# A change to a kernel

A Trainium2 kernel in Tile for eight cores. Each change is traced through the code before it is run; then its result is given, and at the end why.

## The inputs

From the reference program:

~~~python
kernel_name = 'mk_adj_preln_d1_adj_r2_c908dc'
_drawn_inputs = setup_float32
def setup_float32(seed: int=0):
    np.random.seed(seed)
    _w = jnp.asarray
    def _rec_inputs():
        import jax
        import jax.numpy as jnp
        _gk = jax.random.key(0)
        x = -8.776e-05 + 1 * jax.random.normal(jax.random.fold_in(_gk, 1), (10000, 128), jnp.float32)
        _a = jax.random.bernoulli(jax.random.fold_in(_gk, 2), 0.0002, (10000, 10000))
        _a = jnp.logical_or(_a, jnp.eye(10000, dtype=bool))
        _af = _a.astype(jnp.float32)
        _af = _af * jax.random.uniform(jax.random.fold_in(_gk, 3), (10000, 10000), jnp.float32, 0.05, 1)
        adj = _af
        return (x, adj)
    x, adj = _rec_inputs()
    def _L0_gnn_setup():
        import jax, jax.numpy as jnp
        import numpy as np
        N_USER = 10000
        N_ITEM = 10000
        HID = 128
        key = jax.random.key(0)
        k1, k2, k3, k4, k5, k6, k7 = jax.random.split(key, 7)
        scale = 1.0 / np.sqrt(HID)
        return {'user_feat': jax.random.normal(k1, (N_USER, HID), dtype=jnp.float32), 'item_feat': jax.random.normal(k2, (N_ITEM, HID), dtype=jnp.float32), 'adj': jax.random.uniform(k3, (N_USER, N_ITEM), dtype=jnp.float32), 'W_item': jax.random.uniform(k4, (HID, HID), dtype=jnp.float32, minval=-scale, maxval=scale), 'b_item': jax.random.uniform(k5, (HID,), dtype=jnp.float32, minval=-scale, maxval=scale), 'W_user': jax.random.uniform(k6, (HID, HID), dtype=jnp.float32, minval=-scale, maxval=scale), 'b_user': jax.random.uniform(k7, (HID,), dtype=jnp.float32, minval=-scale, maxval=scale)}
    _L0_gnn_all = _L0_gnn_setup()
    _L0_gnn_in = {k: v for k, v in _L0_gnn_all.items() if k in ('item_feat', 'W_item', 'b_item', 'W_user', 'b_user')}
    del _L0_gnn_all
    return {'x': x, 'adj': adj, 'L0_gnn_item_feat': _L0_gnn_in['item_feat'], 'L0_gnn_W_item': _L0_gnn_in['W_item'], 'L0_gnn_b_item': _L0_gnn_in['b_item'], 'L0_gnn_W_user': _L0_gnn_in['W_user'], 'L0_gnn_b_user': _L0_gnn_in['b_user']}
def setup_float32(seed=0):
    import zlib
    import numpy as np
    out = dict(_drawn_inputs(seed))
    spreads = {}
    factors = {}
    for name, (base, spread) in spreads.items():
        noise = np.random.default_rng([zlib.crc32(name.encode()), seed]).standard_normal(out[name].shape)
        drawn = base * np.exp(spread * noise) if base else spread * noise
        out[name] = jnp.asarray(drawn.astype(out[name].dtype))
    for name, factor in factors.items():
        out[name] = (out[name] * factor).astype(out[name].dtype)
    return out
def setup_inputs():
    return {k: jnp.asarray(v).astype(jnp.bfloat16) for k, v in setup_float32(0).items()}
~~~

## The kernel

This version passes the check below.

~~~python
from concourse import bass, mybir, masks
from concourse.libnrt import CoreAddress, get_dma_mask_from_physical
from concourse.replica_groups import logical_to_physical_core_id
BF = mybir.dt.bfloat16
F32 = mybir.dt.float32
U32 = mybir.dt.uint32
AF = mybir.ActivationFunctionType
OP = mybir.AluOpType
GROUP = [list(range(8))]
P = 128
R = 1250
NT = 10
NQ = 40
HQ = 20
def input_shard_spec():
    rows = (("core_a", "core_b", "hbm"), None)
    return {"adj": rows, "x": rows}
def peer(arm, rank):
    phys = logical_to_physical_core_id(arm.logical - arm.logical % 8 + rank, arm.node_id_4)
    to = CoreAddress.from_physical(phys)
    same = phys == arm.pa.phys
    return to, (0xFFFF if same else get_dma_mask_from_physical(arm.pa.phys, phys))
def kernel(tc, ins, outs):
    nc = tc.nc
    adj, x, out = ins["adj"], ins["x"], outs[0]
    feat = ins["L0_gnn_item_feat"]
    pid = nc.scalar.partition_id()
    q0 = nc.s_assert_within(nc.scalar.snap(5 * pid - (pid // 7)), 0, 34,
                            skip_runtime_bounds_check_because="partition_id is in range(8)")
    with (
        tc.sbuf_pool(name="const", bufs=1) as cp,
        tc.sbuf_pool(name="nat", bufs=6) as natp,
        tc.sbuf_pool(name="tr", bufs=6) as trp,
        tc.sbuf_pool(name="wk", bufs=2) as wk,
        tc.psum_pool(name="ps", bufs=2) as psp,
        tc.psum_pool(name="pso", bufs=3) as pso,
    ):
        fl = cp.tile([P, 12, P], BF, name="fl")
        nc.gpsimd.memset(fl[:, 10:12, :], 0.0)
        for a in range(4):
            src = feat[bass.ds(q0 * 64 + 2500 * a, 320), :].rearrange("(q c e) f -> c q (e f)", q=5, c=32, e=2)
            nc.scalar.dma_start(out=fl[32 * a:32 * a + 32, 0:10, :].rearrange("p (q e) f -> p q (e f)", e=2), in_=src)
        for a in range(4):
            nc.scalar.dma_start(
                out=fl[32 * a:32 * a + 2, 10:12, :].rearrange("p e f -> p (e f)"),
                in_=feat[2500 * a + 2496:2500 * a + 2500, :].rearrange("(c e) f -> c (e f)", e=2),
            )
        wi = cp.tile([P, P], BF, name="wi")
        wu = cp.tile([P, P], BF, name="wu")
        bias = cp.tile([P, 2, P], BF, name="bias")
        nc.gpsimd.memset(bias[:], 0.0)
        nc.sync.dma_start(out=wi[:], in_=ins["L0_gnn_W_item"][:, :])
        nc.sync.dma_start(out=wu[:], in_=ins["L0_gnn_W_user"][:, :])
        nc.sync.dma_start(out=bias[0:1, 0, :], in_=ins["L0_gnn_b_item"][:].rearrange("(o f) -> o f", o=1))
        nc.sync.dma_start(out=bias[0:1, 1, :], in_=ins["L0_gnn_b_user"][:].rearrange("(o f) -> o f", o=1))
        xs = cp.tile([P, NT, P], BF, name="xs")
        nc.gpsimd.memset(xs[:, 8:10, :], 0.0)
        ident = cp.tile([P, P], BF, name="ident")
        masks.make_identity(nc, ident[:])
        ones = cp.tile([P, P], BF, name="ones")
        nc.gpsimd.memset(ones[:], 0.0)
        nc.gpsimd.memset(ones[0:1, :], 1.0)
        tmask = cp.tile([P, 4, 32], BF, name="tmask")
        nc.gpsimd.memset(tmask[:], 0.0)
        nc.gpsimd.memset(tmask[0:1, :, 0:2], 1.0)
        eps = cp.tile([P, 1], F32, name="eps")
        nc.gpsimd.memset(eps[:], 1e-5)
        wT = cp.tile([P, 2, P], BF, name="wT")
        pw = psp.tile([P, 4, P], BF, name="ptr")
        nc.tensor.transpose(pw[:, 0, :], wi[:], ident[:])
        nc.tensor.transpose(pw[:, 1, :], wu[:], ident[:])
        nc.vector.tensor_copy(wT[:], pw[:, 0:2, :])
        hl = cp.tile([P, 12, P], BF, name="hl")
        fT = cp.tile([P, 12, P], BF, name="fT")
        for g in range(3):
            pt = psp.tile([P, 4, P], BF, name="ptr")
            for k in range(4):
                nc.tensor.transpose(pt[:, k, :], fl[:, 4 * g + k, :], ident[:])
            nc.vector.tensor_copy(fT[:, 4 * g:4 * g + 4, :], pt[:])
        for g in range(3):
            ph = psp.tile([P, 4, P], F32, name="ph")
            for k in range(4):
                u = 4 * g + k
                lb = tmask[:].rearrange("o a c -> o (a c)") if u >= 10 else ones[:]
                nc.tensor.matmul(ph[:, k, :], lhsT=lb, rhs=bias[:, 0, :], start=True, stop=False)
                nc.tensor.matmul(ph[:, k, :], lhsT=fT[:, u, :], rhs=wT[:, 0, :], start=False, stop=True)
            nc.scalar.copy(hl[:, 4 * g:4 * g + 4, :], ph[:])
        hs = cp.tile([P, 8, 10 * P], BF, name="hs")
        every = cp.tile([P, 7, 5, 2 * P], BF, name="every")
        osb = cp.tile([P, NT, P], BF, name="osb")
        def hblk(q, e):
            if q == 39:
                return hl[:, 10 + e, :]
            r, i = (q // 5, q % 5) if q < 35 else (7, q - 34)
            return hs[:, r, (2 * i + e) * P:(2 * i + e + 1) * P]
        with tc.collective(replica_groups=GROUP, shared_outs=[hs[:], every[:]], sems=6) as cc:
            for arm in tc.SwitchCoreId([mybir.EngineType.Pool], n=128):
                me = arm.logical % 8
                far_mask, near, far = 0, [], []
                src = hl[:, 0:10, :].rearrange("p u f -> p (u f)")
                for r in range(8):
                    to, m = peer(arm, r)
                    d = bass.Dst(hs[:, me, :], rid=to.rid, pnc=to.pnc, write_sem=cc.sems[0].sem)
                    if m == 0xFFFF:
                        near.append(d)
                    else:
                        far.append(d)
                        far_mask = m
                cc.remote_dma_fused([
                    bass.RemoteDMATransfer(dma_engine_mask=0xFFFF ^ far_mask, srcs=[src], dsts=near),
                    bass.RemoteDMATransfer(dma_engine_mask=far_mask, srcs=[src], dsts=far),
                ])
            cc.wait_inc(cc.sems[0], 64, acquire=[hs[:]])
            nc.sync.dma_start(out=xs[:, 0:8, :].rearrange("p (s e) f -> p s (e f)", e=2),
                              in_=x[0:1024, :].rearrange("(s p e) f -> p s (e f)", p=P, e=2))
            nc.sync.dma_start(out=xs[0:113, 8:10, :].rearrange("p e f -> p (e f)"),
                              in_=x[1024:1250, :].rearrange("(p e) f -> p (e f)", e=2))
            uT = cp.tile([P, NT, P], BF, name="uT")
            st = cp.tile([P, NT, 6], F32, name="st")
            mv = cp.tile([P, NT, 2], F32, name="mv")
            for t in range(NT):
                nc.vector.bn_stats(st[:, t, :], xs[:, t, :])
            for t in range(NT):
                nc.vector.bn_aggr(mv[:, t, :], st[:, t, :])
            rstd = cp.tile([P, NT], F32, name="rstd")
            nc.scalar.activation(rstd[:], mv[:, :, 1], AF.Sqrt, bias=eps[:], scale=1.0)
            nc.vector.reciprocal(rstd[:], rstd[:])
            un = cp.tile([P, NT, P], BF, name="un")
            for t in range(NT):
                nc.vector.tensor_scalar(un[:, t, :], xs[:, t, :], mv[:, t, 0:1], rstd[:, t:t + 1], OP.subtract, OP.mult)
            for t0 in range(0, NT, 4):
                n = min(4, NT - t0)
                pt = psp.tile([P, 4, P], BF, name="ptr")
                for k in range(n):
                    nc.tensor.transpose(pt[:, k, :], un[:, t0 + k, :], ident[:])
                nc.scalar.activation(uT[:, t0:t0 + n, :], pt[:, 0:n, :], AF.Relu)
            for t in range(NT):
                s, eo = t // 2, t % 2
                rows = adj[256 * s:256 * s + 256, :] if s < 4 else adj[1024:1250, :]
                rows = rows.rearrange("(m e) j -> e m j", e=2)[eo]
                po = pso.tile([P, P], F32, name="po")
                nc.tensor.matmul(po[:], lhsT=ones[:], rhs=bias[:, 1, :], start=True, stop=False)
                nc.tensor.matmul(po[:], lhsT=uT[:, t, :], rhs=wT[:, 1, :], start=False, stop=False)
                for hf in range(2):
                    nat = natp.tile([P, 4, 64 * HQ], BF, name="nat")
                    w = 1280 if hf == 0 else 1220
                    if hf == 1:
                        nc.gpsimd.memset(nat[:, :, 1220:1280], 0.0)
                    if s == 4:
                        nc.gpsimd.memset(nat[:, 3, 0:w], 0.0)
                    for a in range(4):
                        c0 = 2500 * a + 1280 * hf
                        nb = 4 if s < 4 else 3
                        nc.sync.dma_start(
                            out=nat[32 * a:32 * a + 32, 0:nb, 0:w],
                            in_=rows[0:32 * nb, c0:c0 + w].rearrange("(b r) j -> r b j", r=32))
                        if s == 4:
                            nc.sync.dma_start(out=nat[32 * a:32 * a + 17, 3, 0:w], in_=rows[96:113, c0:c0 + w])
                    tr = trp.tile([P, HQ, 4, 64], BF, name="tr")
                    nc.vector.transpose(
                        tr[:].bitcast(U32).rearrange("p q b r -> p b q r"),
                        nat[:].bitcast(U32).rearrange("p b (q r) -> p b q r", r=32))
                    for ql in range(HQ):
                        q = hf * HQ + ql
                        trv = tr[:, ql, :, :].rearrange("p b (r e) -> p (b r) e", e=2)
                        for e in range(2):
                            nc.tensor.matmul(po[:], lhsT=trv[:, :, e], rhs=hblk(q, e), start=False,
                                             stop=(q == NQ - 1 and e == 1))
                rl = wk.tile([P, P], F32, name="rl")
                nc.scalar.activation(rl[:], po[:], AF.Relu)
                nc.gpsimd.tensor_tensor(osb[:, t, :], rl[:], xs[:, t, :], OP.add)
                if eo == 1:
                    sem = cc.sems[1 + s]
                    for arm in tc.SwitchCoreId([mybir.EngineType.Pool], n=128):
                        me = arm.logical % 8
                        if me == 0:
                            total = sum(bin(peer(arm, r)[1]).count("1") for r in range(1, 8))
                            cc.wait_inc(sem, total, acquire=[every[:, :, s, :]])
                        else:
                            to, m = peer(arm, 0)
                            cc.remote_dma(every[:, me - 1, s, :], osb[:, t - 1:t + 1, :].rearrange("p e f -> p (e f)"),
                                          remote_sem=sem, pid=to.pnc, routing_id=to.rid, dma_engine_mask=m)
                    n = P if s < 4 else 113
                    nr = 2 * n
                    r0 = 256 * s
                    nc.scalar.dma_start(
                        out=out[r0:r0 + nr, :].rearrange("(p e) f -> p (e f)", e=2),
                        in_=osb[0:n, t - 1:t + 1, :].rearrange("p e f -> p (e f)"), cond=pid < 1)
                    dst = out[R:, :].rearrange("(k i) f -> i k f", k=7)[r0:r0 + nr]
                    nc.scalar.dma_start(
                        out=dst.rearrange("(p e) k f -> p k (e f)", e=2),
                        in_=every[0:n, :, s, :], cond=pid < 1)
~~~

## The check

Each version is built for the chip and then run in the instruction-level simulator with its race detector on. The run must end, and the outputs must be finite and agree with the reference within bounds. A version can fail by a data race, a semaphore race, a deadlock, NaN or inf, wrong values, a read of memory that it has not written, or a refusal by the build. The simulator fills memory that was never written with NaN and refuses most reads of bytes that still belong to an earlier tile. Tile gives a tile its slot at its first write; tiles of one tag take their slots in the order in which the code first writes them, while other ready work may be reordered; a deadlock over slots is found when the kernel is built.

## Change 1, to the kernel above

~~~diff
--- before.py
+++ after.py
@@ -10,11 +10,11 @@
 P = 128
 R = 1250
 NT = 10
-NQ = 40
-HQ = 20
+NNAT = 8
+LAST_SPLIT = [(20, 30), (30, 36), (36, 40)]
 def input_shard_spec():
     rows = (("core_a", "core_b", "hbm"), None)
-    return {"adj": rows, "x": rows}
+    return {"adj": rows, "x": rows, "L0_gnn_item_feat": (("core_b", "hbm"), None)}
 def peer(arm, rank):
     phys = logical_to_physical_core_id(arm.logical - arm.logical % 8 + rank, arm.node_id_4)
     to = CoreAddress.from_physical(phys)
@@ -25,168 +25,176 @@
     adj, x, out = ins["adj"], ins["x"], outs[0]
     feat = ins["L0_gnn_item_feat"]
     pid = nc.scalar.partition_id()
-    q0 = nc.s_assert_within(nc.scalar.snap(5 * pid - (pid // 7)), 0, 34,
-                            skip_runtime_bounds_check_because="partition_id is in range(8)")
     with (
         tc.sbuf_pool(name="const", bufs=1) as cp,
-        tc.sbuf_pool(name="nat", bufs=6) as natp,
         tc.sbuf_pool(name="tr", bufs=6) as trp,
-        tc.sbuf_pool(name="wk", bufs=2) as wk,
         tc.psum_pool(name="ps", bufs=2) as psp,
         tc.psum_pool(name="pso", bufs=3) as pso,
     ):
-        fl = cp.tile([P, 12, P], BF, name="fl")
-        nc.gpsimd.memset(fl[:, 10:12, :], 0.0)
-        for a in range(4):
-            src = feat[bass.ds(q0 * 64 + 2500 * a, 320), :].rearrange("(q c e) f -> c q (e f)", q=5, c=32, e=2)
-            nc.scalar.dma_start(out=fl[32 * a:32 * a + 32, 0:10, :].rearrange("p (q e) f -> p q (e f)", e=2), in_=src)
-        for a in range(4):
-            nc.scalar.dma_start(
-                out=fl[32 * a:32 * a + 2, 10:12, :].rearrange("p e f -> p (e f)"),
-                in_=feat[2500 * a + 2496:2500 * a + 2500, :].rearrange("(c e) f -> c (e f)", e=2),
-            )
+        fl = cp.tile([P, 10, 2 * P], BF, name="fl")
         wi = cp.tile([P, P], BF, name="wi")
         wu = cp.tile([P, P], BF, name="wu")
         bias = cp.tile([P, 2, P], BF, name="bias")
-        nc.gpsimd.memset(bias[:], 0.0)
+        ident = cp.tile([P, P], BF, name="ident")
+        ones = cp.tile([P, P], BF, name="ones")
+        eps = cp.tile([P, 1], F32, name="eps")
+        xs = cp.tile([P, NT, P], BF, name="xs")
+        nat = [cp.tile([P, 4, 1280], BF, name=f"nat{i}") for i in range(NNAT)]
         nc.sync.dma_start(out=wi[:], in_=ins["L0_gnn_W_item"][:, :])
-        nc.sync.dma_start(out=wu[:], in_=ins["L0_gnn_W_user"][:, :])
-        nc.sync.dma_start(out=bias[0:1, 0, :], in_=ins["L0_gnn_b_item"][:].rearrange("(o f) -> o f", o=1))
-        nc.sync.dma_start(out=bias[0:1, 1, :], in_=ins["L0_gnn_b_user"][:].rearrange("(o f) -> o f", o=1))
-        xs = cp.tile([P, NT, P], BF, name="xs")
-        nc.gpsimd.memset(xs[:, 8:10, :], 0.0)
-        ident = cp.tile([P, P], BF, name="ident")
+        nc.sync.dma_start(out=fl[:, 0:9, :], in_=feat[0:2304, :].rearrange("(q p e) f -> p q (e f)", p=P, e=2))
         masks.make_identity(nc, ident[:])
-        ones = cp.tile([P, P], BF, name="ones")
-        nc.gpsimd.memset(ones[:], 0.0)
-        nc.gpsimd.memset(ones[0:1, :], 1.0)
-        tmask = cp.tile([P, 4, 32], BF, name="tmask")
-        nc.gpsimd.memset(tmask[:], 0.0)
-        nc.gpsimd.memset(tmask[0:1, :, 0:2], 1.0)
-        eps = cp.tile([P, 1], F32, name="eps")
-        nc.gpsimd.memset(eps[:], 1e-5)
+        nc.vector.memset(fl[96:128, 9, :], 0.0)
+        nc.vector.memset(bias[:], 0.0)
+        nc.vector.memset(ones[:], 0.0)
+        nc.vector.memset(ones[0:1, :], 1.0)
+        nc.vector.memset(eps[:], 1e-5)
+        nc.vector.memset(xs[:, 8:10, :], 0.0)
+        nc.sync.dma_start(out=fl[0:98, 9, :], in_=feat[2304:2500, :].rearrange("(p e) f -> p (e f)", e=2))
+        nc.scalar.dma_start(out=bias[0:1, 0, :], in_=ins["L0_gnn_b_item"][:].rearrange("(o f) -> o f", o=1))
+        nc.scalar.dma_start(out=bias[0:1, 1, :], in_=ins["L0_gnn_b_user"][:].rearrange("(o f) -> o f", o=1))
+        nc.scalar.dma_start(out=wu[:], in_=ins["L0_gnn_W_user"][:, :])
+        nc.scalar.dma_start(out=xs[:, 0:8, :].rearrange("p (s e) f -> p s (e f)", e=2),
+                            in_=x[0:1024, :].rearrange("(s p e) f -> p s (e f)", p=P, e=2))
+        nc.scalar.dma_start(out=xs[0:113, 8:10, :].rearrange("p e f -> p (e f)"),
+                            in_=x[1024:1250, :].rearrange("(p e) f -> p (e f)", e=2))
+        for i in range(1, NNAT, 2):
+            nc.gpsimd.memset(nat[i][:, :, 1220:1280], 0.0)
         wT = cp.tile([P, 2, P], BF, name="wT")
         pw = psp.tile([P, 4, P], BF, name="ptr")
         nc.tensor.transpose(pw[:, 0, :], wi[:], ident[:])
-        nc.tensor.transpose(pw[:, 1, :], wu[:], ident[:])
-        nc.vector.tensor_copy(wT[:], pw[:, 0:2, :])
-        hl = cp.tile([P, 12, P], BF, name="hl")
-        fT = cp.tile([P, 12, P], BF, name="fT")
-        for g in range(3):
+        nc.scalar.copy(wT[:, 0, :], pw[:, 0, :])
+        hl = cp.tile([P, 20, P], BF, name="hl")
+        fT = cp.tile([P, 20, P], BF, name="fT")
+        flv = fl[:].rearrange("p q (e f) -> p (q e) f", e=2)
+        for g in range(5):
             pt = psp.tile([P, 4, P], BF, name="ptr")
             for k in range(4):
-                nc.tensor.transpose(pt[:, k, :], fl[:, 4 * g + k, :], ident[:])
+                nc.tensor.transpose(pt[:, k, :], flv[:, 4 * g + k, :], ident[:])
             nc.vector.tensor_copy(fT[:, 4 * g:4 * g + 4, :], pt[:])
-        for g in range(3):
+        for g in range(5):
             ph = psp.tile([P, 4, P], F32, name="ph")
             for k in range(4):
                 u = 4 * g + k
-                lb = tmask[:].rearrange("o a c -> o (a c)") if u >= 10 else ones[:]
-                nc.tensor.matmul(ph[:, k, :], lhsT=lb, rhs=bias[:, 0, :], start=True, stop=False)
+                nc.tensor.matmul(ph[:, k, :], lhsT=ones[:], rhs=bias[:, 0, :], start=True, stop=False)
                 nc.tensor.matmul(ph[:, k, :], lhsT=fT[:, u, :], rhs=wT[:, 0, :], start=False, stop=True)
             nc.scalar.copy(hl[:, 4 * g:4 * g + 4, :], ph[:])
-        hs = cp.tile([P, 8, 10 * P], BF, name="hs")
+        hs = cp.tile([P, 4, 20 * P], BF, name="hs")
         every = cp.tile([P, 7, 5, 2 * P], BF, name="every")
         osb = cp.tile([P, NT, P], BF, name="osb")
-        def hblk(q, e):
-            if q == 39:
-                return hl[:, 10 + e, :]
-            r, i = (q // 5, q % 5) if q < 35 else (7, q - 34)
-            return hs[:, r, (2 * i + e) * P:(2 * i + e + 1) * P]
-        with tc.collective(replica_groups=GROUP, shared_outs=[hs[:], every[:]], sems=6) as cc:
-            for arm in tc.SwitchCoreId([mybir.EngineType.Pool], n=128):
-                me = arm.logical % 8
-                far_mask, near, far = 0, [], []
-                src = hl[:, 0:10, :].rearrange("p u f -> p (u f)")
-                for r in range(8):
-                    to, m = peer(arm, r)
-                    d = bass.Dst(hs[:, me, :], rid=to.rid, pnc=to.pnc, write_sem=cc.sems[0].sem)
-                    if m == 0xFFFF:
-                        near.append(d)
-                    else:
-                        far.append(d)
-                        far_mask = m
-                cc.remote_dma_fused([
-                    bass.RemoteDMATransfer(dma_engine_mask=0xFFFF ^ far_mask, srcs=[src], dsts=near),
-                    bass.RemoteDMATransfer(dma_engine_mask=far_mask, srcs=[src], dsts=far),
-                ])
-            cc.wait_inc(cc.sems[0], 64, acquire=[hs[:]])
-            nc.sync.dma_start(out=xs[:, 0:8, :].rearrange("p (s e) f -> p s (e f)", e=2),
-                              in_=x[0:1024, :].rearrange("(s p e) f -> p s (e f)", p=P, e=2))
-            nc.sync.dma_start(out=xs[0:113, 8:10, :].rearrange("p e f -> p (e f)"),
-                              in_=x[1024:1250, :].rearrange("(p e) f -> p (e f)", e=2))
-            uT = cp.tile([P, NT, P], BF, name="uT")
-            st = cp.tile([P, NT, 6], F32, name="st")
-            mv = cp.tile([P, NT, 2], F32, name="mv")
+        uT = cp.tile([P, NT, P], BF, name="uT")
+        un = cp.tile([P, NT, P], BF, name="un")
+        st = cp.tile([P, NT, 6], F32, name="st")
+        mv = cp.tile([P, NT, 2], F32, name="mv")
+        rstd = cp.tile([P, NT], F32, name="rstd")
+        def user_branch():
             for t in range(NT):
                 nc.vector.bn_stats(st[:, t, :], xs[:, t, :])
             for t in range(NT):
                 nc.vector.bn_aggr(mv[:, t, :], st[:, t, :])
-            rstd = cp.tile([P, NT], F32, name="rstd")
             nc.scalar.activation(rstd[:], mv[:, :, 1], AF.Sqrt, bias=eps[:], scale=1.0)
             nc.vector.reciprocal(rstd[:], rstd[:])
-            un = cp.tile([P, NT, P], BF, name="un")
-            for t in range(NT):
-                nc.vector.tensor_scalar(un[:, t, :], xs[:, t, :], mv[:, t, 0:1], rstd[:, t:t + 1], OP.subtract, OP.mult)
+            for t in range(NT):
+                nc.vector.tensor_scalar(un[:, t, :], xs[:, t, :], mv[:, t, 0:1], rstd[:, t:t + 1],
+                                        OP.subtract, OP.mult)
+        def user_transposes():
+            pw = psp.tile([P, 4, P], BF, name="ptr")
+            nc.tensor.transpose(pw[:, 0, :], wu[:], ident[:])
+            nc.scalar.copy(wT[:, 1, :], pw[:, 0, :])
             for t0 in range(0, NT, 4):
                 n = min(4, NT - t0)
                 pt = psp.tile([P, 4, P], BF, name="ptr")
                 for k in range(n):
                     nc.tensor.transpose(pt[:, k, :], un[:, t0 + k, :], ident[:])
                 nc.scalar.activation(uT[:, t0:t0 + n, :], pt[:, 0:n, :], AF.Relu)
-            for t in range(NT):
-                s, eo = t // 2, t % 2
-                rows = adj[256 * s:256 * s + 256, :] if s < 4 else adj[1024:1250, :]
-                rows = rows.rearrange("(m e) j -> e m j", e=2)[eo]
-                po = pso.tile([P, P], F32, name="po")
-                nc.tensor.matmul(po[:], lhsT=ones[:], rhs=bias[:, 1, :], start=True, stop=False)
+        def hblk(q, e):
+            o = (2 * (q // 4) + e) * P
+            return hs[:, q % 4, o:o + P]
+        pos = {}
+        def load(t, hf):
+            s, eo = t // 2, t % 2
+            rows = adj[256 * s:256 * s + 256, :] if s < 4 else adj[1024:1250, :]
+            rows = rows.rearrange("(m e) j -> e m j", e=2)[eo]
+            n = nat[(2 * t + hf) % NNAT]
+            tr = trp.tile([P, 20, 4, 64], BF, name="tr")
+            parts = LAST_SPLIT if (t == NT - 1 and hf == 1) else [(20 * hf, 20 * hf + 20)]
+            for qa, qb in parts:
+                la = 64 * (qa - 20 * hf)
+                w = min(64 * qb, 2500) - 64 * qa
+                for a in range(4):
+                    c0 = 2500 * a + 64 * qa
+                    nb = 4 if s < 4 else 3
+                    nc.sync.dma_start(
+                        out=n[32 * a:32 * a + 32, 0:nb, la:la + w],
+                        in_=rows[0:32 * nb, c0:c0 + w].rearrange("(b r) j -> r b j", r=32))
+                    if s == 4:
+                        nc.sync.dma_start(out=n[32 * a:32 * a + 17, 3, la:la + w], in_=rows[96:113, c0:c0 + w])
+                ql = qa - 20 * hf
+                nq = qb - qa
+                nc.vector.transpose(
+                    tr[:, ql:ql + nq].bitcast(U32).rearrange("p q b r -> p b q r"),
+                    n[:, :, la:la + 64 * nq].bitcast(U32).rearrange("p b (q r) -> p b q r", r=32))
+            return tr
+        def mms(t, hf, tr):
+            if hf == 0:
+                pos[t] = pso.tile([P, P], F32, name="po")
+            po = pos[t]
+            for ql in range(20):
+                q = hf * 20 + ql
+                trv = tr[:, ql, :, :].rearrange("p b (r e) -> p (b r) e", e=2)
+                for e in range(2):
+                    nc.tensor.matmul(po[:], lhsT=trv[:, :, e], rhs=hblk(q, e), start=(q == 0 and e == 0), stop=False)
+            if hf == 1:
                 nc.tensor.matmul(po[:], lhsT=uT[:, t, :], rhs=wT[:, 1, :], start=False, stop=False)
-                for hf in range(2):
-                    nat = natp.tile([P, 4, 64 * HQ], BF, name="nat")
-                    w = 1280 if hf == 0 else 1220
-                    if hf == 1:
-                        nc.gpsimd.memset(nat[:, :, 1220:1280], 0.0)
-                    if s == 4:
-                        nc.gpsimd.memset(nat[:, 3, 0:w], 0.0)
-                    for a in range(4):
-                        c0 = 2500 * a + 1280 * hf
-                        nb = 4 if s < 4 else 3
-                        nc.sync.dma_start(
-                            out=nat[32 * a:32 * a + 32, 0:nb, 0:w],
-                            in_=rows[0:32 * nb, c0:c0 + w].rearrange("(b r) j -> r b j", r=32))
-                        if s == 4:
-                            nc.sync.dma_start(out=nat[32 * a:32 * a + 17, 3, 0:w], in_=rows[96:113, c0:c0 + w])
-                    tr = trp.tile([P, HQ, 4, 64], BF, name="tr")
-                    nc.vector.transpose(
-                        tr[:].bitcast(U32).rearrange("p q b r -> p b q r"),
-                        nat[:].bitcast(U32).rearrange("p b (q r) -> p b q r", r=32))
-                    for ql in range(HQ):
-                        q = hf * HQ + ql
-                        trv = tr[:, ql, :, :].rearrange("p b (r e) -> p (b r) e", e=2)
-                        for e in range(2):
-                            nc.tensor.matmul(po[:], lhsT=trv[:, :, e], rhs=hblk(q, e), start=False,
-                                             stop=(q == NQ - 1 and e == 1))
-                rl = wk.tile([P, P], F32, name="rl")
-                nc.scalar.activation(rl[:], po[:], AF.Relu)
-                nc.gpsimd.tensor_tensor(osb[:, t, :], rl[:], xs[:, t, :], OP.add)
-                if eo == 1:
-                    sem = cc.sems[1 + s]
-                    for arm in tc.SwitchCoreId([mybir.EngineType.Pool], n=128):
-                        me = arm.logical % 8
-                        if me == 0:
-                            total = sum(bin(peer(arm, r)[1]).count("1") for r in range(1, 8))
-                            cc.wait_inc(sem, total, acquire=[every[:, :, s, :]])
-                        else:
-                            to, m = peer(arm, 0)
-                            cc.remote_dma(every[:, me - 1, s, :], osb[:, t - 1:t + 1, :].rearrange("p e f -> p (e f)"),
-                                          remote_sem=sem, pid=to.pnc, routing_id=to.rid, dma_engine_mask=m)
-                    n = P if s < 4 else 113
-                    nr = 2 * n
-                    r0 = 256 * s
-                    nc.scalar.dma_start(
-                        out=out[r0:r0 + nr, :].rearrange("(p e) f -> p (e f)", e=2),
-                        in_=osb[0:n, t - 1:t + 1, :].rearrange("p e f -> p (e f)"), cond=pid < 1)
-                    dst = out[R:, :].rearrange("(k i) f -> i k f", k=7)[r0:r0 + nr]
-                    nc.scalar.dma_start(
-                        out=dst.rearrange("(p e) k f -> p k (e f)", e=2),
-                        in_=every[0:n, :, s, :], cond=pid < 1)
+                nc.tensor.matmul(po[:], lhsT=ones[:], rhs=bias[:, 1, :], start=False, stop=True)
+        with tc.collective(replica_groups=GROUP, shared_outs=[hs[:], every[:]], sems=6) as cc:
+            for arm in tc.SwitchCoreId([mybir.EngineType.Pool], n=128):
+                me = arm.logical % 8
+                k = me % 4
+                xf = []
+                for i in range(4):
+                    dsts = []
+                    for r in range(me - k, me - k + 4):
+                        to, m = peer(arm, r)
+                        assert m == 0xFFFF
+                        dsts.append(bass.Dst(hs[32 * k:32 * k + 32, i, :], rid=to.rid, pnc=to.pnc,
+                                             write_sem=cc.sems[0].sem))
+                    src = hl[32 * i:32 * i + 32, :, :].rearrange("p u f -> p (u f)")
+                    xf.append(bass.RemoteDMATransfer(dma_engine_mask=0xF << (4 * i), srcs=[src], dsts=dsts))
+                cc.remote_dma_fused(xf)
+            cc.wait_inc(cc.sems[0], 64, acquire=[hs[:]])
+            def epi(t):
+                nc.vector.scalar_tensor_tensor(osb[:, t, :], pos.pop(t)[:], 0.0, xs[:, t, :], OP.max, OP.add)
+                if t % 2 == 0:
+                    return
+                s = t // 2
+                sem = cc.sems[1 + s]
+                for arm in tc.SwitchCoreId([mybir.EngineType.Pool], n=128):
+                    me = arm.logical % 8
+                    if me == 0:
+                        total = sum(bin(peer(arm, r)[1]).count("1") for r in range(1, 8))
+                        cc.wait_inc(sem, total, acquire=[every[:, :, s, :]])
+                    else:
+                        to, m = peer(arm, 0)
+                        cc.remote_dma(every[:, me - 1, s, :], osb[:, t - 1:t + 1, :].rearrange("p e f -> p (e f)"),
+                                      remote_sem=sem, pid=to.pnc, routing_id=to.rid, dma_engine_mask=m)
+                n = P if s < 4 else 113
+                nr = 2 * n
+                r0 = 256 * s
+                nc.scalar.dma_start(
+                    out=out[r0:r0 + nr, :].rearrange("(p e) f -> p (e f)", e=2),
+                    in_=osb[0:n, t - 1:t + 1, :].rearrange("p e f -> p (e f)"), cond=pid < 1)
+                dst = out[R:, :].rearrange("(k i) f -> i k f", k=7)[r0:r0 + nr]
+                nc.scalar.dma_start(
+                    out=dst.rearrange("(p e) k f -> p k (e f)", e=2),
+                    in_=every[0:n, :, s, :], cond=pid < 1)
+            for t in range(NT):
+                tr = load(t, 0)
+                mms(t, 0, tr)
+                tr = load(t, 1)
+                if t == 0:
+                    user_branch()
+                    user_transposes()
+                if t > 0:
+                    epi(t - 1)
+                mms(t, 1, tr)
+            epi(NT - 1)
~~~

### Trace

1. The diff in order.
   - `NQ`/`HQ` go; `NNAT = 8` and `LAST_SPLIT` arrive.
   - `L0_gnn_item_feat` becomes sharded over `("core_b", "hbm")`.
   - `q0`, the pools `nat` and `wk`, and `tmask` go.
   - `fl` becomes [128, 10, 256]. Eight fixed `nat` tiles sit in the bufs=1 pool. Several memsets move to VectorE, and loads move between SP and ACT.
   - `hl`/`fT` become 20 blocks, and `hs` becomes [128, 4, 2560].
   - `wT` is written in two halves, and the user branch becomes functions.
   - `load`, `mms` and `epi` replace the body of the t loop. `po` now starts on q=0 and ends on the bias.
   - The exchange becomes four transfers to four cores on `cc.sems[0]`. The `sems[1+s]` lines move into `epi`.

2. Does the hidden layout match the adjacency? `feat[0:2304]` as `(q p e)` puts local row 256Q+2p+e in `fl[p, Q, e]`, and `flv` gives u=2Q+e. Transfer i sends `hl[32i:32i+32]` to `hs[32k:32k+32, i]`, so `hs[32k+c, i, u]` holds row 2500k+256Q+64i+2c+e. On the other side, `nat[32a+r, b, 64q+2c+e]` becomes `tr[32a+c, q, b, 2r+e]`, column 2500a+64q+2c+e. With q=4Q+i these are the same row. `hblk` reads slot q%4 at block 2(q//4)+e: q=0 is slot 0, block 0; q=21 is slot 1, block 10; q=39 is slot 3, block 18+e. All fit 20 blocks.

3. Is the shard of a core its k? `adj` uses order core_a, core_b, hbm with rank 0..7 and 1250 rows. Dropping the leading axis leaves the rank modulo 4 if the axes are 2×2×2. That gives 2500 rows, which is exactly what `feat[2304:2500]` ends on. The mesh sizes are not printed, but every row count agrees.

4. Padding of `fl`: block 9 loads 98 partitions, and `nc.vector.memset(fl[96:128, 9, :], 0.0)` covers 96..127. The overlap of 96 and 97 is a write after a write on one tile, which Tile orders as written. Partitions 98..127 yield the bias alone in `hl`, finite but not zero as `tmask` gave. Does it leak? Those correspond to q=39, c≥2, columns 1220..1279 of the hf=1 half. `nat` there is zero, by the memset on odd `nat`. Product zero.

5. Do those zeros survive? The index (2t+hf)%8 is odd exactly for hf=1. The load for (20, 40) has la=0 and w=2500-1280=1220. For the last split: (20,30) gives la 0, w 640; (30,36) gives la 640, w 384; (36,40) gives la 1024, w 196, ending at 1220. Nothing rewrites 1220..1279. The last transpose reads 1024..1279, all written. The three cover tr q slots 0..9, 10..15, 16..19, hence all 20.

6. With `nat[:, 3, 0:w]` no longer zeroed for s=4, what do partitions 17..31 of each group hold in block 3? t=8 uses `nat0` and `nat1`, filled earlier by t=0 and t=4; t=9 uses `nat2` and `nat3`, filled by t=1 and t=5. Stale, finite, and of the same tile, so neither unwritten nor another tile's. They reach only rows m=113..127 of `po`. The output takes `osb[0:113]` and `every[0:113]`. `xs` beyond 113 is zeroed, so those rows stay finite.

7. Semaphore count on `cc.sems[0]`: each receiver gets four senders, four transfers each, with mask `0xF << (4*i)` of four engines: 4·4·4=64. The wait is 64. The old scheme's eight senders reached 64 as well. The masks are disjoint and together make 0xFFFF. Destinations of one sender differ by i, and senders differ by partitions, so no bytes collide. All 128 partitions and four slots get written before `acquire=[hs[:]]`.

8. `assert m == 0xFFFF` for the four cores of a half: is it met? The old code split near from far and allowed one far mask, and its 64 is consistent with four near cores. `get_dma_mask_from_physical` is not printed; the Trainium skill's account of a chip as two dies of four cores supports it. A small doubt remains.

9. Does core 0 know that a far core's `every` write may land? Cores 4..7 no longer exchange `hs` with cores 0..3, so the old data dependency is gone. `every` on core 0 is written only by the other seven cores, each into its own slot, and listed in `shared_outs`. The group still covers all eight, and a collective has ready signals that peers wait for; the old first remote write rested on these too. `total` is unchanged, and each `sems[1+s]` serves one s.

10. PSUM: `ptr` 2, `ph` 2, `po` 3 banks, seven of eight. In `po`, `start` is at q=0,e=0 and nothing earlier writes it; the user matmul and the bias add, and the bias has `stop=True`. At t=1: po(0) awaits `epi(0)` while po(1) runs, two live of three. Each group has its own bank, so no start clears another.

11. `epi`: `scalar_tensor_tensor(osb, po, 0.0, xs, max, add)` is max(po,0)+x on VectorE, with one PSUM input and one SBUF input. The Trainium skill permits one PSUM tensor input there. The result goes to SBUF as bf16.

12. Deadlock over `tr`? VectorE order at t: two transposes, then `epi(t-1)`. A transpose of t needs a slot released by `mms(t-3)`, which needs `po` slots freed by `epi(t-6)`; all earlier. `user_branch` comes after `load(0,1)` and needs only `xs`. `mms(0,1)` reads `uT` and `wT[:,1]`, whose writers `user_transposes` traces first. No cycle.

13. SBUF per partition in bytes: `nat` 81920, `tr` 61440, `hs` 20480, `every` 17920, `fl`+`hl`+`fT` 15360, `xs`+`osb`+`uT`+`un` 10240, weights and `bias`/`ident`/`ones`/`wT` 2048, `st`/`mv`/`rstd`/`eps` padded 448. Sum 209856. By the Trainium skill 224 KiB less 16 KiB leaves about 208 KiB, so about 3,000 to spare. It fits, unless a helper takes hidden space.

14. Operands: the sliced `bitcast(U32)` starts at even offsets with a contiguous last dim, and the strides are b=640, q=32, r=1, four dims as on the output side. Memsets on VectorE start at partition 0 or 96.

15. Forecast: no fault followed to failure. The riskiest new access is the partition-shifting exchange into `hs`; 64 increments and `cc.wait_inc(cc.sems[0], 64, acquire=[hs[:]])` close it. The residual doubts are the tight SBUF total and the build-time assert. A pass is expected.

Verdict before the run: it passes the check (chance of passing: 77 in 100).

### Result

The version passed the check.

## Why change 1 passed

A near version read memory that it had not written, or went out of bounds:

~~~text
concourse.bass_interp.WorkerFailure: Worker process crashed during simulation: 1 (exit code 1), 2 (exit code 1), 5 (exit code 1), 6 (exit code 1), 7 (exit code 1), 8 (exit code 1)
Worker 1 raised RuntimeError: Attempt to read data for sbuf tensor uT_235 (id: 28) accessed memory that's uninitialized
(The other workers' errors are in this exception's `raised`, and on stderr.)
~~~

From that version to this one:

~~~diff
--- before.py
+++ after.py
@@ -190,10 +190,9 @@
             for t in range(NT):
                 tr = load(t, 0)
-                if t == 1:
-                    user_transposes()
                 mms(t, 0, tr)
                 tr = load(t, 1)
                 if t == 0:
                     user_branch()
+                    user_transposes()
                 if t > 0:
                     epi(t - 1)
~~~

The easiest place to break is the first trip of the t loop. Moving the user term to the end of the group means `mms(0, 1, tr)` already reads `lhsT=uT[:, t, :], rhs=wT[:, 1, :]`, while those bytes are written only by `user_transposes()`. The program keeps this right by calling `user_transposes()` directly after `user_branch()` under `if t == 0:`, ahead of `mms(t, 1, tr)`. `un` is therefore written before it is transposed, and all ten blocks of `uT` before block 0 is read.

The near version called it under `if t == 1:` before `mms(t, 0, tr)`, one trip after `mms(0, 1, tr)` had read `uT`. Its message, `sbuf tensor uT_235` "accessed memory that's uninitialized", fits that read; the half `wT[:, 1, :]` was equally unwritten there.

The rule comes from the check: unwritten memory may as a rule not be read. Tile orders a reader after writers already traced, so a later write cannot serve an earlier read.

The exchange also holds by count: four senders, four transfers each, four engines per mask, 4·4·4 = 64. The later reads of `hs` wait for `cc.wait_inc(cc.sems[0], 64, acquire=[hs[:]])`, which by itself holds no engine.

The trace in hindsight. The forecast was right. Step 12 decided it: it places `user_transposes` before `mms(0,1)`, the point the near version missed, though step 15 ranked the exchange as riskier.

Step 12 has one false count: "VectorE order at t: two transposes" fails at t=9, where `LAST_SPLIT` gives one plus three, four in all; its slot distances, t-3 for `tr` and t-6 for `po`, recount correctly. It also says that `user_branch` needs only `xs`; the `AF.Sqrt` activation there reads `eps` too (`bias=eps[:]`), which is set earlier, so no cycle follows. The space sum of step 13 recounts to 209856, leaving about 3,000.

Step 3 assumed a 2×2×2 mesh, step 8 rested on the unprinted `get_dma_mask_from_physical`, and step 9 on unprinted ready signals. The pass settles, for the simulator, the shard rows, the assert, the fit in space and the writes into `every`; on a chip, not run.

To carry over. When a term moves to the end of an accumulation and its operands are prepared inside the loop, check on the first trip that the preparing call is traced before the first matmul that reads them.
